# A change to a kernel

A Trainium2 kernel in Tile for eight cores. Each change is traced through the code before it is run; then its result is given, and at the end why.

## The inputs

From the reference program:

~~~python
kernel_name = 'mk_adj_resnorm_d2_adj_r2_1bdeec'
~~~

The reference program's inputs, by name, type and shape, before any split over the cores:

~~~text
x: bfloat16 [32, 256, 128]
adj: bfloat16 [32, 256, 256]
L0_gnn_w_se: bfloat16 [3, 128]
L0_gnn_b_se: bfloat16 [3]
L0_gnn_conv1_w: bfloat16 [128, 128, 1]
L0_gnn_bn1_g: bfloat16 [128]
L0_gnn_bn1_b: bfloat16 [128]
L0_gnn_bn1_m: bfloat16 [128]
L0_gnn_bn1_v: bfloat16 [128]
L0_gnn_conv2_w: bfloat16 [128, 128, 17]
L0_gnn_bn2_g: bfloat16 [128]
L0_gnn_bn2_b: bfloat16 [128]
L0_gnn_bn2_m: bfloat16 [128]
L0_gnn_bn2_v: bfloat16 [128]
L0_gnn_w_msg: bfloat16 [128, 128]
L0_gnn_b_msg: bfloat16 [128]
L0_gnn_w_ih: bfloat16 [384, 256]
L0_gnn_b_ih: bfloat16 [384]
L0_gnn_w_hh: bfloat16 [384, 128]
L0_gnn_b_hh: bfloat16 [384]
L1_gnn_eps: bfloat16 [1]
L1_gnn_W1: bfloat16 [128, 256]
L1_gnn_b1: bfloat16 [256]
L1_gnn_W2: bfloat16 [256, 128]
L1_gnn_b2: bfloat16 [128]
~~~

## The kernel

This version passes the check below.

~~~python
import numpy as np
import concourse.bass as bass
import concourse.tile as tile
from concourse import mybir
from concourse.libnrt import PhysicalAddress
from concourse.replica_groups import get_dma_mask_from_physical, logical_to_physical_core_id
BF = mybir.dt.bfloat16
F32 = mybir.dt.float32
AF = mybir.ActivationFunctionType
OP = mybir.AluOpType
EPS = 1e-5
NB = 4
P = 128
NT = 9
def input_shard_spec():
    eight = ("core_a", "core_b", "hbm")
    return {"x": (eight, None, None), "adj": (eight, None, None)}
def _dist_masks():
    rows = {
        0: (1, 0, 0, 0, 2, 0, 0, 0),
        1: (0, 1, 0, 0, 0, 0, 0, -1),
        2: (0, 1, -1, 0, 0, 0, 0, -1),
        3: (0, 0, 0, 1, 0, -1, 0, 0),
        4: (0, 0, 0, 1, 0, -1, 1, 0),
    }
    m = np.zeros((P, 8), np.float32)
    for p in range(P):
        m[p] = rows.get((p % 32) // 3, 0)
    return m
def kernel(tc: tile.TileContext, ins: dict, outs: list) -> None:
    nc = tc.nc
    pe, act, dve, pool, sp = nc.tensor, nc.scalar, nc.vector, nc.gpsimd, nc.sync
    out = outs[0][:]
    ins = {k: v[:] for k, v in ins.items()}
    E_ = mybir.EngineType
    with (
        tc.sbuf_pool(name="sb", bufs=1) as sb,
        tc.sbuf_pool(name="wk", bufs=4) as wk,
        tc.psum_pool(name="ps", bufs=8) as ps,
        tc.manual_schedule(engines={E_.PE, E_.Activation, E_.DVE, E_.Pool}),
    ):
        def bank(dt=F32):
            return ps.tile([P, 512 if dt == F32 else 1024], dt, name="bank", tag="bank")
        x_nat = sb.tile([P, NB, 2, P], BF, name="x_nat")
        adj_nat = sb.tile([P, NB, 2, 256], BF, name="adj_nat")
        c2_nat = sb.tile([P, P, 17], BF, name="c2_nat")
        c1_nat = sb.tile([P, P], BF, name="c1_nat")
        wmsg_nat = sb.tile([P, P], BF, name="wmsg_nat")
        wih_nat = sb.tile([P, 3, 256], BF, name="wih_nat")
        whh_nat = sb.tile([P, 3, P], BF, name="whh_nat")
        w1 = sb.tile([P, 256], BF, name="w1")
        w2 = sb.tile([P, 2, P], BF, name="w2")
        wse_nat = sb.tile([3, P], BF, name="wse_nat")
        vec_vg = sb.tile([4, P], BF, name="vec_vg")
        vec_mb = [sb.tile([2, P], BF, name=f"vec_mb{i}") for i in range(2)]
        vec_b = sb.tile([8, P], BF, name="vec_b")
        bmsg = sb.tile([1, P], BF, name="bmsg")
        b2 = sb.tile([1, P], BF, name="b2")
        eps_bc = sb.tile([P, 1], BF, name="eps_bc")
        masks = sb.tile([P, 8], F32, name="masks")
        masks_dram = nc.inline_tensor(_dist_masks(), name="dist_masks")
        every = sb.tile([P, NB, 8, 256], BF, name="every")
        outt = sb.tile([P, NB, 2, P], BF, name="outt")
        xv = ins["x"].rearrange("b (p j) d -> p b j d", j=2)
        av = ins["adj"].rearrange("b (p j) m -> p b j m", j=2)
        bn = lambda i, n: ins[f"L0_gnn_bn{i}_{n}"].unsqueeze(0)
        sp.dma_start(out=x_nat[:, 0:2], in_=xv[:, 0:2])
        sp.dma_start(out=x_nat[:, 2:4], in_=xv[:, 2:4])
        sp.dma_start(out=c1_nat[:], in_=ins["L0_gnn_conv1_w"].rearrange("o i k -> o (i k)"))
        sp.dma_start(out=vec_mb[0][0:1, :], in_=bn(1, "m"))
        sp.dma_start(out=vec_mb[0][1:2, :], in_=bn(1, "b"))
        sp.dma_start(out=wse_nat[:], in_=ins["L0_gnn_w_se"])
        sp.dma_start(out=c2_nat[:], in_=ins["L0_gnn_conv2_w"])
        sp.dma_start(out=masks[:], in_=masks_dram[:, :])
        sp.dma_start(out=adj_nat[:, 0:2], in_=av[:, 0:2])
        sp.dma_start(out=adj_nat[:, 2:4], in_=av[:, 2:4])
        sp.dma_start(out=wmsg_nat[:], in_=ins["L0_gnn_w_msg"])
        sp.dma_start(out=bmsg[:], in_=ins["L0_gnn_b_msg"].unsqueeze(0))
        sp.dma_start(out=wih_nat[:], in_=ins["L0_gnn_w_ih"].rearrange("(g p) c -> p g c", p=P))
        sp.dma_start(out=whh_nat[:], in_=ins["L0_gnn_w_hh"].rearrange("(g p) c -> p g c", p=P))
        sp.dma_start(out=w1[:], in_=ins["L1_gnn_W1"])
        sp.dma_start(out=w2[:], in_=ins["L1_gnn_W2"].rearrange("(k p) d -> p k d", p=P))
        sp.dma_start(out=b2[:], in_=ins["L1_gnn_b2"].unsqueeze(0))
        sp.dma_start(out=eps_bc[:], in_=ins["L1_gnn_eps"].unsqueeze(0).partition_broadcast(P))
        zeros = sb.tile([P, 512], BF, name="zeros")
        ident_f = sb.tile([P, P], F32, name="ident_f")
        ident = sb.tile([P, P], BF, name="ident")
        cent2 = sb.tile([P, P], BF, name="cent2")
        cent = sb.tile([P, P], BF, name="cent")
        centm = sb.tile([P, P], BF, name="centm")
        ones = sb.tile([1, P], BF, name="ones")
        mhalf = sb.tile([P, 8], F32, name="mhalf")
        root_eps = sb.tile([P, 1], F32, name="root_eps")
        hpad = sb.tile([P, 3, NB, 136], BF, name="hpad")
        wse_rep = sb.tile([P, 32], BF, name="wse_rep")
        pool.memset(ident_f[:], 0.0)
        pool.dma_start(out=vec_vg[0:1, :], in_=bn(1, "v"))
        pool.affine_select(
            out=ident_f[:], in_=ident_f[:], compare_op=OP.not_equal, fill=1.0, base=0,
            pattern=[[-1, P]], channel_multiplier=1,
        )
        pool.dma_start(out=vec_vg[1:2, :], in_=bn(2, "v"))
        pool.dma_start(out=vec_vg[2:3, :], in_=bn(1, "g"))
        pool.dma_start(out=vec_vg[3:4, :], in_=bn(2, "g"))
        pool.dma_start(out=vec_b[0:3, :], in_=ins["L0_gnn_b_ih"].rearrange("(g p) -> g p", p=P))
        pool.dma_start(out=vec_b[3:6, :], in_=ins["L0_gnn_b_hh"].rearrange("(g p) -> g p", p=P))
        pool.dma_start(out=vec_b[6:8, :], in_=ins["L1_gnn_b1"].rearrange("(g p) -> g p", p=P))
        pool.dma_start(out=vec_mb[1][0:1, :], in_=bn(2, "m"))
        pool.dma_start(out=vec_mb[1][1:2, :], in_=bn(2, "b"))
        dve.memset(zeros[:], 0.0)
        dve.memset(mhalf[:], -0.5)
        dve.memset(root_eps[:], (EPS / P) ** 0.5)
        dve.memset(ones[:], 1.0)
        dve.memset(hpad[:, :, :, 0:4], 0.0)
        dve.memset(hpad[:, :, :, 132:136], 0.0)
        dve.memset(wse_rep[:], 0.0)
        dve.tensor_copy(ident[:], ident_f[:])
        dve.tensor_scalar(cent2[:], ident_f[:], 2.0, -2.0 / P, op0=OP.mult, op1=OP.add)
        dve.tensor_scalar(centm[:], ident_f[:], -1.0, 1.0 / P, op0=OP.mult, op1=OP.add)
        dve.tensor_scalar(cent[:], ident_f[:], -1.0 / P, None, op0=OP.add)
        for b in range(NB):
            dve.memset(every[:, b, 1:8].rearrange("p r f -> p (r f)").bitcast(F32), 0.0)
        def warm(n):
            t = bank()
            for _ in range(n):
                pe.matmul(t[:], zeros[:, 0:P], zeros[:], start=True, stop=True)
        warm(5)
        xT = sb.tile([P, NB, 2, P], BF, name="xT")
        xTb = xT[:].rearrange("p b j n -> p b (j n)")
        for h in range(2):
            t = bank(BF)
            for k in range(4):
                b, j = 2 * h + k // 2, k % 2
                pe.transpose(t[:, k * P : (k + 1) * P], x_nat[:, b, j, :], ident[:])
            dst = xT[:, 2 * h : 2 * h + 2].rearrange("p b j n -> p (b j n)")
            if h == 0:
                act.copy(dst, t[:, 0:512])
            else:
                dve.tensor_copy(dst, t[:, 0:512])
        c1T = sb.tile([P, P], BF, name="c1T")
        t = bank(BF)
        pe.transpose(t[:, 0:P], c1_nat[:], ident[:])
        pe.transpose(t[:, P : P + 3], wse_nat[:], ident[0:3, 0:3])
        dve.tensor_copy(c1T[:], t[:, 0:P])
        dve.tensor_copy(
            wse_rep[:, 0:15].rearrange("p (r c) -> p r c", c=3),
            t[:, P : P + 3].unsqueeze(1).to_broadcast([P, 5, 3]),
        )
        vg = sb.tile([P, 4], F32, name="vg")
        bns = sb.tile([P, 2], F32, name="bns")
        s_ps = bank()
        for b in range(NB):
            pe.matmul(s_ps[32 * b : 32 * b + 32, 0:256], wse_rep[:], xTb[:, b], start=True, stop=True)
        c1_ps = []
        for h in range(2):
            t = bank()
            pe.matmul(t[:], c1T[:], xT[:, 2 * h : 2 * h + 2].rearrange("p b j n -> p (b j n)"), start=True, stop=True)
            c1_ps.append(t)
        t = bank(BF)
        pe.transpose(t[:, 0:4], vec_vg[:], ident[0:4, 0:4])
        dve.tensor_scalar(bns[:], t[:, 0:2], EPS, None, op0=OP.add)
        dve.tensor_copy(vg[:], t[:, 0:4])
        pool.tensor_tensor(bns[:], bns[:], mhalf[:, 0:2], op=OP.pow)
        warm(2)
        dve.tensor_tensor(bns[:], bns[:], vg[:, 2:4], op=OP.mult)
        diag2 = sb.tile([P, P], BF, name="diag2")
        dve.tensor_scalar(diag2[:], ident[:], bns[:, 1:2], None, op0=OP.mult)
        bnt = [sb.tile([P, 1], F32, name=f"bnt{i}") for i in range(2)]
        def shift(i):
            mb = sb.tile([P, 2], F32, name=f"mb{i}")
            t = bank(BF)
            pe.transpose(t[:, 0:2], vec_mb[i][:], ident[0:2, 0:2])
            dve.tensor_copy(mb[:], t[:, 0:2])
            dve.tensor_tensor(bnt[i][:], mb[:, 0:1], bns[:, i : i + 1], op=OP.mult)
            dve.tensor_tensor(bnt[i][:], mb[:, 1:2], bnt[i][:], op=OP.subtract)
        shift(0)
        sh = sb.tile([P, 256], BF, name="sh")
        q = sb.tile([P, 256], F32, name="q")
        qhi = sb.tile([P, 256], BF, name="qhi")
        tl = sb.tile([P, 256], F32, name="tl")
        tr = sb.tile([P, 256], F32, name="tr")
        L = sb.tile([P, 256], BF, name="L")
        R = sb.tile([P, 256], BF, name="R")
        mk = lambda i: masks[:, i : i + 1]
        dve.tensor_copy(sh[:], s_ps[:, 0:256])
        dve.tensor_tensor(q[:], sh[:], sh[:], op=OP.mult)
        pool.tensor_scalar(tl[:], sh[:], mk(0), mk(3), op0=OP.mult, op1=OP.add)
        pool.tensor_scalar(tr[:], sh[:], mk(4), mk(7), op0=OP.mult, op1=OP.add)
        dve.tensor_tensor(qhi[:], sh[:], sh[:], op=OP.mult)
        for h in range(2):
            tv = c1_ps[h][:].rearrange("p (b j n) -> p j b n", b=2, j=2)
            act.activation(
                hpad[:, 0:2, 2 * h : 2 * h + 2, 4:132], tv, AF.Relu, bias=bnt[0][:], scale=bns[:, 0:1]
            )
        dve.scalar_tensor_tensor(tl[:], q[:], mk(1), tl[:], op0=OP.mult, op1=OP.add)
        dve.scalar_tensor_tensor(tr[:], q[:], mk(5), tr[:], op0=OP.mult, op1=OP.add)
        dve.scalar_tensor_tensor(L[:], qhi[:], mk(2), tl[:], op0=OP.mult, op1=OP.add)
        dve.scalar_tensor_tensor(R[:], qhi[:], mk(6), tr[:], op0=OP.mult, op1=OP.add)
        for h in range(2):
            bs = slice(2 * h, 2 * h + 2)
            dve.tensor_tensor(hpad[:, 2, bs, 4:132], hpad[:, 0, bs, 4:132], hpad[:, 1, bs, 4:132], op=OP.add)
        E = sb.tile([P, NT, P], BF, name="E")
        D0 = sb.tile([P, NT, P], BF, name="D0")
        D1 = sb.tile([P, NT, P], BF, name="D1")
        O = sb.tile([P, 8, P], BF, name="O")
        for taps, dst in (((0, 2, 4, 6), E[:, 0:4]), ((8, 10, 12, 14), E[:, 4:8]),
                          ((16,), E[:, 8:9]), ((1, 3, 5, 7), O[:, 0:4]), ((9, 11, 13, 15), O[:, 4:8])):
            t = bank()
            for n, k in enumerate(taps):
                pe.matmul(
                    t[:, n * P : (n + 1) * P], c2_nat[:, :, k], diag2[:], start=n == 0, stop=n == len(taps) - 1
                )
            act.copy(dst.rearrange("p k o -> p (k o)"), t[:, 0 : len(taps) * P])
        adjT = sb.tile([P, NB, 2, 256], BF, name="adjT")
        AM = sb.tile([P, NB, 2, 256], BF, name="AM")
        adj_ps = []
        for h in range(2):
            t = bank(BF)
            for bb in range(2):
                b = 2 * h + bb
                for i in range(2):
                    for j in range(2):
                        pe.transpose(
                            t[:, bb * 512 + i * 256 + j * P :][:, 0:P],
                            adj_nat[:, b, j, :].rearrange("p (q i) -> p i q", i=2)[:, i, :], ident[:],
                        )
            adj_ps.append(t)
        def evac_adj(h):
            dve.tensor_copy(adjT[:, 2 * h : 2 * h + 2].rearrange("p b i n -> p (b i n)"), adj_ps[h][:])
        A = sb.tile([P, NB, 2, 256], BF, name="A")
        for b in range(NB):
            t = bank()
            rows = slice(32 * b, 32 * b + 32)
            for i in range(2):
                pe.matmul(
                    t[:, 256 * i : 256 * i + 256], L[rows, i * P : (i + 1) * P], R[rows, :], start=True, stop=True,
                    tile_position=(32 * b, 0),
                )
            act.activation(A[:, b].rearrange("p i n -> p (i n)"), t[:], AF.Exp)
        evac_adj(0)
        dve.tensor_tensor(D0[:, 0:8], O[:], E[:, 0:8], op=OP.subtract)
        dve.tensor_scalar(D0[:, 8:9], E[:, 8:9], -1.0, None, op0=OP.mult)
        pool.tensor_tensor(D1[:, 1:9], O[:], E[:, 1:9], op=OP.subtract)
        pool.tensor_scalar(D1[:, 0:1], E[:, 0:1], -1.0, None, op0=OP.mult)
        sg = sb.tile([1, 1], F32, name="sg")
        act.activation(sg[:], mhalf[0:1, 0:1], AF.Sigmoid)
        wmsgT = sb.tile([P, P], BF, name="wmsgT")
        t = bank(BF)
        pe.transpose(t[:, 0:P], wmsg_nat[:], ident[:])
        dve.tensor_copy(wmsgT[:], t[:, 0:P])
        for b in range(2):
            dve.tensor_tensor(AM[:, b], A[:, b], adjT[:, b], op=OP.mult)
        wihT = sb.tile([P, 2, 3, P], BF, name="wihT")
        whhT = sb.tile([P, 3, P], BF, name="whhT")
        msg = sb.tile([P, NB, 2, P], BF, name="msg")
        xnmp = sb.tile([P, NB, 256], BF, name="xnmp")
        xc = sb.tile([P, NB, 256], BF, name="xc")
        def conv_m(h):
            m = bank()
            for k in range(NT):
                pe.matmul(
                    m[:, 0:256], E[:, k, :], hpad[:, 2, 2 * h : 2 * h + 2, k : k + P], start=k == 0, stop=k == NT - 1
                )
            return m
        def conv_u(h, m):
            tm = wk.tile([P, 2, P], BF, name="tm")
            act.copy(tm[:].rearrange("p b n -> p (b n)"), m[:, 0:256])
            u = wk.tile([P, 2, 2, P], BF, name="u")
            for b in range(2):
                pool.tensor_tensor(
                    u[:, b], tm[:, b].unsqueeze(1).to_broadcast([P, 2, P]), xT[:, 2 * h + b], op=OP.add
                )
            return u
        def conv_q(h, q0, j):
            D, src = ((D0, 1), (D1, 0))[j]
            for k in range(NT):
                pe.matmul(
                    q0[:, j * 256 : j * 256 + 256], D[:, k, :], hpad[:, src, 2 * h : 2 * h + 2, k : k + P],
                    start=j == 0 and k == 0, stop=False,
                )
        def conv_end(h, q0, u):
            for j in range(2):
                pe.matmul(q0[:, j * 256 : j * 256 + 256], ident[:], u[:, :, j, :], start=False, stop=j == 1)
            act.activation(
                xc[:, 2 * h : 2 * h + 2].rearrange("p b (j n) -> p j b n", j=2),
                q0[:].rearrange("p (j b n) -> p j b n", j=2, b=2), AF.Relu, bias=bnt[1][:],
            )
        def messages(h):
            t = bank()
            pe.matmul(t[:], ones[:], bmsg[:].unsqueeze(1).to_broadcast([1, 4, P]), start=True, stop=False)
            for k in range(4):
                b, i = 2 * h + k // 2, k % 2
                pe.matmul(t[:, k * P : (k + 1) * P], xT[:, b, i, :], wmsgT[:], start=False, stop=k == 3)
            act.activation(msg[:, 2 * h : 2 * h + 2].rearrange("p b i e -> p (b i e)"), t[:], AF.Relu)
        def pass_messages(h):
            t = bank()
            for bb in range(2):
                b = 2 * h + bb
                for i in range(2):
                    pe.matmul(
                        t[:, bb * 256 : bb * 256 + 256], msg[:, b, i, :], AM[:, b, i, :], start=i == 0, stop=i == 1
                    )
            act.copy(xnmp[:, 2 * h : 2 * h + 2].rearrange("p b n -> p (b n)"), t[:])
        m = conv_m(0)
        messages(0)
        u0 = conv_u(0, m)
        messages(1)
        t = bank(BF)
        for c in range(2):
            for g in range(3):
                pe.transpose(t[:, (c * 3 + g) * P :][:, 0:P], wih_nat[:, g, c * P : (c + 1) * P], ident[:])
        dve.tensor_copy(wihT[:].rearrange("p c g o -> p (c g o)"), t[:, 0 : 6 * P])
        t = bank(BF)
        for g in range(3):
            pe.transpose(t[:, g * P : (g + 1) * P], whh_nat[:, g, :], ident[:])
        dve.tensor_copy(whhT[:].rearrange("p g o -> p (g o)"), t[:, 0 : 3 * P])
        shift(1)
        t = bank(BF)
        pe.transpose(t[:, 0:8], vec_b[:], ident[0:8, 0:8])
        vb = sb.tile([P, 8], F32, name="vb")
        dve.tensor_copy(vb[:], t[:, 0:8])
        brz = sb.tile([P, 2], F32, name="brz")
        dve.tensor_tensor(brz[:], vb[:, 0:2], vb[:, 3:5], op=OP.add)
        dve.tensor_scalar(brz[:, 1:2], brz[:, 1:2], -1.0, None, op0=OP.mult)
        evac_adj(1)
        for b in range(2, 4):
            dve.tensor_tensor(AM[:, b], A[:, b], adjT[:, b], op=OP.mult)
        diag = sb.tile([P, P], BF, name="diag")
        e1 = sb.tile([P, 1], F32, name="e1")
        dve.tensor_scalar(e1[:], eps_bc[:], 1.0, None, op0=OP.add)
        dve.tensor_scalar(diag[:], ident[:], e1[:], None, op0=OP.mult)
        w2c = sb.tile([P, 2, P], BF, name="w2c")
        b2c = sb.tile([1, P], BF, name="b2c")
        wm = sb.tile([P, 3], F32, name="wm")
        dve.reduce_sum(wm[:, 0:2], w2[:], axis=mybir.AxisListType.X)
        dve.reduce_sum(wm[0:1, 2:3], b2[:], axis=mybir.AxisListType.X)
        dve.tensor_scalar(wm[:, 0:2], wm[:, 0:2], 1.0 / P, None, op0=OP.mult)
        dve.tensor_scalar(wm[0:1, 2:3], wm[0:1, 2:3], 1.0 / P, None, op0=OP.mult)
        for k in range(2):
            dve.tensor_scalar(w2c[:, k, :], w2[:, k, :], wm[:, k : k + 1], None, op0=OP.subtract)
        dve.tensor_scalar(b2c[:], b2[:], wm[0:1, 2:3], None, op0=OP.subtract)
        def self_loops(h):
            for i in range(2):
                blk = adjT[:, 2 * h : 2 * h + 2, i, i * P : (i + 1) * P]
                pool.tensor_tensor(blk, blk, diag[:].unsqueeze(1).to_broadcast([P, 2, P]), op=OP.add)
        q0 = bank()
        conv_q(0, q0, 0)
        pass_messages(0)
        conv_q(0, q0, 1)
        conv_end(0, q0, u0)
        self_loops(0)
        gs = {}
        def gates_a(b):
            rg, zn = bank(), bank()
            gs[b] = rg, zn
            r_, g_, z_, n_ = rg[:, 0:256], rg[:, 256:512], zn[:, 0:256], zn[:, 256:512]
            x_, p_ = xTb[:, b], xnmp[:, b]
            pe.matmul(r_, whhT[:, 0, :], x_, start=True, stop=False)
            pe.matmul(g_, whhT[:, 2, :], x_, start=False, stop=False)
            pe.matmul(z_, whhT[:, 1, :], x_, start=True, stop=False)
            pe.matmul(r_, wihT[:, 1, 0, :], p_, start=False, stop=False)
            pe.matmul(z_, wihT[:, 1, 1, :], p_, start=False, stop=False)
            pe.matmul(n_, wihT[:, 1, 2, :], p_, start=False, stop=False)
        def gates_b(b):
            rg, zn = gs[b]
            r_, g_, z_, n_ = rg[:, 0:256], rg[:, 256:512], zn[:, 0:256], zn[:, 256:512]
            c_ = xc[:, b]
            pe.matmul(r_, wihT[:, 0, 0, :], c_, start=False, stop=True)
            pe.matmul(z_, wihT[:, 0, 1, :], c_, start=False, stop=False)
            pe.matmul(n_, wihT[:, 0, 2, :], c_, start=False, stop=True)
            r = wk.tile([P, 256], BF, name="r")
            zc = wk.tile([P, 256], BF, name="zc")
            act.activation(r[:], r_, AF.Sigmoid, bias=brz[:, 0:1])
            act.activation(zc[:], z_, AF.Sigmoid, bias=brz[:, 1:2], scale=-1.0)
            un = wk.tile([P, 256], BF, name="un")
            dve.scalar_tensor_tensor(un[:], g_, vb[:, 5:6], r[:], op0=OP.add, op1=OP.mult)
            xz = wk.tile([P, 256], BF, name="xz")
            dve.tensor_tensor(xz[:], xTb[:, b], zc[:], op=OP.mult)
            gs[b] = n_, un, zc, xz
        def s1(b):
            n_, un, zc, xz = gs[b]
            pe.matmul(n_, ident[:], un[:], start=False, stop=True, skip_group_check=True)
            nn = wk.tile([P, 256], BF, name="nn")
            act.activation(nn[:], n_, AF.Tanh, bias=vb[:, 2:3])
            nz = wk.tile([P, 256], BF, name="nz")
            dve.tensor_tensor(nz[:], nn[:], zc[:], op=OP.mult)
            c = bank()
            for j in range(2):
                cs = slice(j * P, (j + 1) * P)
                pe.matmul(c[:, cs], xT[:, b, j, :], cent2[:], start=j == 0, stop=False)
                pe.matmul(c[:, cs], xz[:, cs], centm[:], start=False, stop=False)
            gs[b] = c, nz
        def rstd(c):
            rs = wk.tile([P, 2], F32, name="rs")
            sq = wk.tile([P, P], BF, name="sq")
            for j in range(2):
                cj = c[:, j * P : (j + 1) * P]
                act.activation(
                    sq[:], cj, AF.Square, bias=root_eps[:], scale=P**-0.5, accum_out=rs[:, j : j + 1]
                )
            pool.tensor_tensor(rs[:], rs[:], mhalf[:, 0:2], op=OP.pow)
            return rs
        def s2(b):
            c, nz = gs[b]
            for j in range(2):
                cs = slice(j * P, (j + 1) * P)
                pe.matmul(c[:, cs], nz[:, cs], cent[:], start=False, stop=j == 1)
            rs = rstd(c)
            x1 = wk.tile([P, 2, P], BF, name="x1")
            dve.tensor_tensor(
                x1[:], c[:, 0:256].rearrange("p (j d) -> p j d", j=2), rs[:].unsqueeze(2).to_broadcast([P, 2, P]),
                op=OP.mult,
            )
            gs[b] = x1
        def s3(b):
            x1 = gs[b]
            ag = bank()
            for i in range(2):
                pe.matmul(ag[:, 0:256], x1[:, i, :], adjT[:, b, i, :], start=i == 0, stop=i == 1)
            hT = wk.tile([P, 256], BF, name="hT")
            act.copy(hT[:], ag[:, 0:256])
            o = bank()
            pe.matmul(
                o[:, 0:256], ones[:], b2c[:].unsqueeze(1).to_broadcast([1, 2, P]), start=True, stop=False
            )
            pe.matmul(o[:, 0:256], ident[:], x1[:].rearrange("p j d -> p (j d)"), start=False, stop=False)
            gs[b] = hT, o
        def s4(b):
            hT, o = gs[b]
            h1 = wk.tile([P, 2, 256], BF, name="h1")
            for k in range(2):
                t1 = bank()
                pe.matmul(t1[:, 0:256], w1[:, k * P : (k + 1) * P], hT[:], start=True, stop=True)
                if k == 0:
                    act.activation(h1[:, k, :], t1[:, 0:256], AF.Relu, bias=vb[:, 6:7])
                else:
                    dve.tensor_scalar(h1[:, k, :], t1[:, 0:256], vb[:, 7:8], 0.0, op0=OP.add, op1=OP.max)
            gs[b] = h1, o
        def s5(b):
            h1, o = gs[b]
            for k in range(2):
                for j in range(2):
                    pe.matmul(
                        o[:, j * P : (j + 1) * P], h1[:, k, j * P : (j + 1) * P], w2c[:, k, :],
                        start=False, stop=k == 1 and j == 1,
                    )
            rs = rstd(o)
            dve.tensor_tensor(
                outt[:, b], o[:, 0:256].rearrange("p (j d) -> p j d", j=2),
                rs[:].unsqueeze(2).to_broadcast([P, 2, P]), op=OP.mult,
            )
        ov = out.rearrange("(r b) (p j) d -> b p r (j d)", b=NB, j=2)
        def gather(cc, b):
            for arm in tc.SwitchCoreId([E_.Pool], n=128):
                r = arm.logical % 8
                first = arm.logical - r
                phys = [logical_to_physical_core_id(first + k) for k in range(8)]
                masks_in = [get_dma_mask_from_physical(p, phys[0]) for p in phys[1:]]
                root = PhysicalAddress.from_phys(phys[0])
                if r:
                    cc.remote_dma(
                        every[:, b, r, :], outt[:, b].rearrange("p j d -> p (j d)"), remote_sem=cc.sems[b],
                        pid=root.pnc, routing_id=root.rid, dma_engine_mask=masks_in[r - 1],
                    )
                else:
                    cc.wait_entry_barrier(synchronizes=[every[:, b]])
                    cc.wait_inc(cc.sems[b], sum(m.bit_count() for m in masks_in), acquire=[every[:, b]])
            sp.dma_start(out=ov[b][:, 0, :], in_=outt[:, b].rearrange("p j d -> p (j d)"))
            sp.dma_start(out=ov[b][:, 1:8, :], in_=every[:, b, 1:8, :])
        with tc.collective(replica_groups=[list(range(8))], shared_outs=[every[:]], sems=NB) as cc:
            gates_a(0)
            gates_b(0)
            gates_a(1)
            gates_b(1)
            m = conv_m(1)
            u1 = conv_u(1, m)
            s1(0)
            q1 = bank()
            conv_q(1, q1, 0)
            s1(1)
            s2(0)
            conv_q(1, q1, 1)
            s2(1)
            pass_messages(1)
            self_loops(1)
            conv_end(1, q1, u1)
            s3(0)
            gates_a(2)
            s4(0)
            s3(1)
            gates_b(2)
            gates_a(3)
            s5(0)
            s4(1)
            gates_b(3)
            s5(1)
            s1(2)
            s1(3)
            s2(2)
            gather(cc, 0)
            s2(3)
            gather(cc, 1)
            s3(2)
            s4(2)
            s3(3)
            s5(2)
            s4(3)
            s5(3)
            gather(cc, 2)
            gather(cc, 3)
~~~

## The check

Each version is built for the chip and then run in the instruction-level simulator with its race detector on. The run must end, and the outputs must be finite and agree with the reference within bounds. A version can fail by a data race, a semaphore race, a deadlock, NaN or inf, wrong values, a read of memory that it has not written, or a refusal by the build. The simulator fills memory that was never written with NaN and refuses most reads of bytes that still belong to an earlier tile. Tile gives a tile its slot at its first write; tiles of one tag take their slots in the order in which the code first writes them, while other ready work may be reordered; a deadlock over slots is found when the kernel is built.

## Change 1, to the kernel above

~~~diff
--- before.py
+++ after.py
@@ -55,7 +55,7 @@
         vec_mb = [sb.tile([2, P], BF, name=f"vec_mb{i}") for i in range(2)]
         vec_b = sb.tile([8, P], BF, name="vec_b")
         bmsg = sb.tile([1, P], BF, name="bmsg")
-        b2 = sb.tile([1, P], BF, name="b2")
+        b2 = sb.tile([P, P], BF, name="b2")
         eps_bc = sb.tile([P, 1], BF, name="eps_bc")
         masks = sb.tile([P, 8], F32, name="masks")
         masks_dram = nc.inline_tensor(_dist_masks(), name="dist_masks")
@@ -80,12 +80,11 @@
         sp.dma_start(out=whh_nat[:], in_=ins["L0_gnn_w_hh"].rearrange("(g p) c -> p g c", p=P))
         sp.dma_start(out=w1[:], in_=ins["L1_gnn_W1"])
         sp.dma_start(out=w2[:], in_=ins["L1_gnn_W2"].rearrange("(k p) d -> p k d", p=P))
-        sp.dma_start(out=b2[:], in_=ins["L1_gnn_b2"].unsqueeze(0))
+        sp.dma_start(out=b2[:], in_=ins["L1_gnn_b2"].unsqueeze(0).partition_broadcast(P))
         sp.dma_start(out=eps_bc[:], in_=ins["L1_gnn_eps"].unsqueeze(0).partition_broadcast(P))
         zeros = sb.tile([P, 512], BF, name="zeros")
         ident_f = sb.tile([P, P], F32, name="ident_f")
         ident = sb.tile([P, P], BF, name="ident")
-        cent2 = sb.tile([P, P], BF, name="cent2")
         cent = sb.tile([P, P], BF, name="cent")
         centm = sb.tile([P, P], BF, name="centm")
         ones = sb.tile([1, P], BF, name="ones")
@@ -115,11 +114,10 @@
         dve.memset(hpad[:, :, :, 132:136], 0.0)
         dve.memset(wse_rep[:], 0.0)
         dve.tensor_copy(ident[:], ident_f[:])
-        dve.tensor_scalar(cent2[:], ident_f[:], 2.0, -2.0 / P, op0=OP.mult, op1=OP.add)
         dve.tensor_scalar(centm[:], ident_f[:], -1.0, 1.0 / P, op0=OP.mult, op1=OP.add)
         dve.tensor_scalar(cent[:], ident_f[:], -1.0 / P, None, op0=OP.add)
-        for b in range(NB):
-            dve.memset(every[:, b, 1:8].rearrange("p r f -> p (r f)").bitcast(F32), 0.0)
+        def clear(b):
+            pool.memset(every[:, b, 1:8].rearrange("p r f -> p (r f)").bitcast(F32), 0.0)
         def warm(n):
             t = bank()
             for _ in range(n):
@@ -148,19 +146,22 @@
         )
         vg = sb.tile([P, 4], F32, name="vg")
         bns = sb.tile([P, 2], F32, name="bns")
+        warm(1)
         s_ps = bank()
         for b in range(NB):
             pe.matmul(s_ps[32 * b : 32 * b + 32, 0:256], wse_rep[:], xTb[:, b], start=True, stop=True)
+        t = bank(BF)
+        pe.transpose(t[:, 0:4], vec_vg[:], ident[0:4, 0:4])
+        dve.tensor_scalar(bns[:], t[:, 0:2], EPS, None, op0=OP.add)
+        dve.tensor_copy(vg[:], t[:, 0:4])
+        pool.tensor_tensor(bns[:], bns[:], mhalf[:, 0:2], op=OP.pow)
+        clear(0)
+        clear(1)
         c1_ps = []
         for h in range(2):
             t = bank()
             pe.matmul(t[:], c1T[:], xT[:, 2 * h : 2 * h + 2].rearrange("p b j n -> p (b j n)"), start=True, stop=True)
             c1_ps.append(t)
-        t = bank(BF)
-        pe.transpose(t[:, 0:4], vec_vg[:], ident[0:4, 0:4])
-        dve.tensor_scalar(bns[:], t[:, 0:2], EPS, None, op0=OP.add)
-        dve.tensor_copy(vg[:], t[:, 0:4])
-        pool.tensor_tensor(bns[:], bns[:], mhalf[:, 0:2], op=OP.pow)
         warm(2)
         dve.tensor_tensor(bns[:], bns[:], vg[:, 2:4], op=OP.mult)
         diag2 = sb.tile([P, P], BF, name="diag2")
@@ -330,15 +331,15 @@
         dve.tensor_scalar(e1[:], eps_bc[:], 1.0, None, op0=OP.add)
         dve.tensor_scalar(diag[:], ident[:], e1[:], None, op0=OP.mult)
         w2c = sb.tile([P, 2, P], BF, name="w2c")
-        b2c = sb.tile([1, P], BF, name="b2c")
+        b2c = sb.tile([P, P], BF, name="b2c")
         wm = sb.tile([P, 3], F32, name="wm")
         dve.reduce_sum(wm[:, 0:2], w2[:], axis=mybir.AxisListType.X)
-        dve.reduce_sum(wm[0:1, 2:3], b2[:], axis=mybir.AxisListType.X)
+        dve.reduce_sum(wm[:, 2:3], b2[:], axis=mybir.AxisListType.X)
         dve.tensor_scalar(wm[:, 0:2], wm[:, 0:2], 1.0 / P, None, op0=OP.mult)
-        dve.tensor_scalar(wm[0:1, 2:3], wm[0:1, 2:3], 1.0 / P, None, op0=OP.mult)
+        dve.tensor_scalar(wm[:, 2:3], wm[:, 2:3], 1.0 / P, None, op0=OP.mult)
         for k in range(2):
             dve.tensor_scalar(w2c[:, k, :], w2[:, k, :], wm[:, k : k + 1], None, op0=OP.subtract)
-        dve.tensor_scalar(b2c[:], b2[:], wm[0:1, 2:3], None, op0=OP.subtract)
+        dve.tensor_scalar(b2c[:], b2[:], wm[:, 2:3], None, op0=OP.subtract)
         def self_loops(h):
             for i in range(2):
                 blk = adjT[:, 2 * h : 2 * h + 2, i, i * P : (i + 1) * P]
@@ -349,6 +350,8 @@
         conv_q(0, q0, 1)
         conv_end(0, q0, u0)
         self_loops(0)
+        clear(2)
+        clear(3)
         gs = {}
         def gates_a(b):
             rg, zn = bank(), bank()
@@ -375,7 +378,7 @@
             un = wk.tile([P, 256], BF, name="un")
             dve.scalar_tensor_tensor(un[:], g_, vb[:, 5:6], r[:], op0=OP.add, op1=OP.mult)
             xz = wk.tile([P, 256], BF, name="xz")
-            dve.tensor_tensor(xz[:], xTb[:, b], zc[:], op=OP.mult)
+            dve.scalar_tensor_tensor(xz[:], zc[:], -2.0, xTb[:, b], op0=OP.add, op1=OP.mult)
             gs[b] = n_, un, zc, xz
         def s1(b):
             n_, un, zc, xz = gs[b]
@@ -387,8 +390,7 @@
             c = bank()
             for j in range(2):
                 cs = slice(j * P, (j + 1) * P)
-                pe.matmul(c[:, cs], xT[:, b, j, :], cent2[:], start=j == 0, stop=False)
-                pe.matmul(c[:, cs], xz[:, cs], centm[:], start=False, stop=False)
+                pe.matmul(c[:, cs], xz[:, cs], centm[:], start=j == 0, stop=False)
             gs[b] = c, nz
         def rstd(c):
             rs = wk.tile([P, 2], F32, name="rs")
@@ -420,13 +422,11 @@
             hT = wk.tile([P, 256], BF, name="hT")
             act.copy(hT[:], ag[:, 0:256])
             o = bank()
-            pe.matmul(
-                o[:, 0:256], ones[:], b2c[:].unsqueeze(1).to_broadcast([1, 2, P]), start=True, stop=False
-            )
-            pe.matmul(o[:, 0:256], ident[:], x1[:].rearrange("p j d -> p (j d)"), start=False, stop=False)
-            gs[b] = hT, o
+            x1b = wk.tile([P, 2, P], BF, name="x1b")
+            pool.tensor_tensor(x1b[:], x1[:], b2c[:].unsqueeze(1).to_broadcast([P, 2, P]), op=OP.add)
+            gs[b] = hT, o, x1b
         def s4(b):
-            hT, o = gs[b]
+            hT, o, x1b = gs[b]
             h1 = wk.tile([P, 2, 256], BF, name="h1")
             for k in range(2):
                 t1 = bank()
@@ -435,6 +435,7 @@
                     act.activation(h1[:, k, :], t1[:, 0:256], AF.Relu, bias=vb[:, 6:7])
                 else:
                     dve.tensor_scalar(h1[:, k, :], t1[:, 0:256], vb[:, 7:8], 0.0, op0=OP.add, op1=OP.max)
+            pe.matmul(o[:, 0:256], ident[:], x1b[:].rearrange("p j d -> p (j d)"), start=True, stop=False)
             gs[b] = h1, o
         def s5(b):
             h1, o = gs[b]
@@ -472,26 +473,26 @@
             gates_b(0)
             gates_a(1)
             gates_b(1)
+            s1(0)
             m = conv_m(1)
             u1 = conv_u(1, m)
-            s1(0)
+            s1(1)
+            s2(0)
             q1 = bank()
             conv_q(1, q1, 0)
-            s1(1)
-            s2(0)
+            s2(1)
             conv_q(1, q1, 1)
-            s2(1)
+            conv_end(1, q1, u1)
+            s3(0)
             pass_messages(1)
             self_loops(1)
-            conv_end(1, q1, u1)
-            s3(0)
+            s3(1)
+            s4(0)
             gates_a(2)
-            s4(0)
-            s3(1)
             gates_b(2)
+            s4(1)
+            s5(0)
             gates_a(3)
-            s5(0)
-            s4(1)
             gates_b(3)
             s5(1)
             s1(2)
@@ -503,8 +504,8 @@
             s3(2)
             s4(2)
             s3(3)
+            s4(3)
             s5(2)
-            s4(3)
             s5(3)
             gather(cc, 2)
             gather(cc, 3)
~~~

### Trace

1. The hunks in the diff's order.
   - `b2` grows from `[1, P]` to `[P, P]`, and its load gains `partition_broadcast(P)`.
   - `cent2` is removed, both the tile and its writer.
   - The `every` memsets move from DVE to Pool as `clear(b)`: `clear(0)` and `clear(1)` after the `pow`, `clear(2)` and `clear(3)` after `self_loops(0)`.
   - `warm(1)` is added before `s_ps`, taking one more `bank` tile.
   - The `vec_vg` transpose and `bns` work move ahead of `c1_ps`.
   - `b2c` becomes `[P, P]`; `wm` column 2 spans all partitions.
   - `xz` becomes `(zc - 2) * x`, and `s1` drops the `cent2` matmul, so `centm` carries `start=j == 0`.
   - `s3` replaces two matmuls into `o` with a Pool add into a new tag `x1b`; `s4` writes `o` first, with `start=True`.
   - The order inside the collective changes.

2. Names. Does anything still read `cent2`? Its only reader was the removed matmul in `s1`. `ones` keeps its reader in `messages`. `clear` is defined before its first call. `t` is rebound by the `vec_vg` transpose, but `c1_ps` is appended inside its own loop, and both `bns` and `vg` read the transposed `t` before that loop rebinds it.

3. Shapes of the bias path. `b2` is now read as `[128, 128]`. `reduce_sum(wm[:, 2:3], b2[:])` yields `[128, 1]` in F32; the scaling writes the same column; `b2c` subtracts it as a per-partition scalar. All 128 partitions of `b2` are written by the broadcast load, whose source may repeat. The form `unsqueeze(0).partition_broadcast(P)` is already used for `eps_bc`, with one element per partition; here the source is `[1, 128]`. How the builder treats the middle shape is not printed. Broadcast, it gives 128 x 128 elements, matching the destination.

4. Does the gate algebra hold? Before: `x·2C - (x·zc)·C`, with C the centring matrix, `cent2` = 2C and `centm` = -C. Now `xz = (zc - 2)x`, and `xz·(-C) = (2 - zc)x·C`, the same value. The diagonal of `centm`, -127/128, and its off-diagonal, 1/128, are exact in bf16. The new rounding is that of `(zc - 2)x` to bf16, about 2^-9 relative, comparable with the bf16 roundings already around it. The operands are `zc` and `xTb[:, b]`, both SBUF starting at partition 0, with an immediate scalar, so the two-input quadrant hazard does not arise.

5. PSUM flags of `c`. For j=0 the matmul on columns 0..127 has `start=True` and clears the bits of the whole bank. For j=1, columns 128..255 have `start=False` on clear bits, so they are overwritten. `s2` then adds `nz·cent` to both halves with their bits set. As the Trainium skill's PSUM page describes, a first matmul clears the bank and later ones add or overwrite by the bit, which is exactly this pattern.

6. PSUM flags of `o`. The first write is now in `s4`: `o[:, 0:256]`, `ident`, `x1b`, `start=True`. `s5` adds four matmuls with `start=False`, all later in PE order. Value: x1 + b2c + h1·w2c, as before, with x1 + b2c rounded once to bf16. The bank belongs to one tile, so no other group clears it.

7. Is `x1b` legal and written in time? Pool reads `x1` and `b2c`, both SBUF, and writes SBUF; PSUM is not touched. `b2c` is written by DVE before the collective. The PE read in `s4(b)` follows the write in `s3(b)`, with the edge tracked through the tile. Four instances use four slots, so none is reused.

8. Slots of `bank`, 8 in all, counted by first write to last access in code order. Early: `s_ps`, the two `c1_ps` tiles and one temporary make 4. After `gates_a(0)`: rg0, zn0. After `gates_b(1)`: zn0, zn1. `s1(0)`: c0, zn1, then `m` makes 3. After `s1(1)`: c0, c1. After `s2(0)`: c1, then q1 makes 2. `conv_end` frees q1. `s4(0)` takes two t1 and then o0, one held at a time. `gates_a(2)` holds o0, rg2, zn2. `s4(1)` holds o0, o1, zn2 and two t1, so 5. `gates_a(3)` after `s5(0)`: o1, zn2, rg3, zn3. The tail has `s1(2)`, `s1(3)` with c2, c3; then `s4(3)` has o2 and one t1 or o3. No point reaches 8.
   The delayed first write of `o` also raises the question of order against t1: the code writes t1 twice before `o`, and each t1 is released by its evacuation, which does not need `o`.

9. Other `wk` tags. Each per-batch tag has four instances for four slots. `rs` and `sq` have eight uses, but each pair ends within its own `s2` or `s5`, before the reuse. `u` and `tm` have two each.

10. Reordered reads. `gates_a(2)` reads `xnmp[:, 2]`, written by `pass_messages(1)` earlier. `gates_b(2)` reads `xc[:, 2]`, written by `conv_end(1, ...)` earlier. `s3(0)` and `s3(1)` read `adjT[:, 0:2]`, finished by `self_loops(0)`. `s3(2)` follows `self_loops(1)`. `AM[:, 2:4]` was read from `adjT` before `self_loops(1)`. `s4(0)` and `s4(1)` each follow their own `s3`.

11. The clears. Could a peer's write reach `every` before its memset? All four `clear` calls stand before `with tc.collective(... shared_outs=[every[:]])`, and `every` is declared there as shared. The root waits on the entry barrier with `synchronizes=[every[:, b]]`. The memset covers 7·256 bf16 = 1792 elements, 896 F32, 4-byte aligned. `gather` reads `every[:, b, 1:8]`, the cleared rows, on every core.

12. Pool blocking. On the root, `wait_inc` in `gather(1)` now stands before the `x1b` adds of batches 2 and 3. Can that form a cycle? The awaited sends need peers' `outt[:, 0]` and `outt[:, 1]`, done by `s5(0)` and `s5(1)` before the gathers in code. A peer's Pool does not wait for the root's batch 2 or 3. The wait only delays, as it already did for the `pow` in `s5(2)`.

13. Space. `b2` and `b2c` already span 256 bytes per partition as one-row tiles. `cent2` frees 256 bytes; `x1b` adds 4·512 = 2048 bytes. Growth is small.

14. Weighing. No step found an unwritten read, an overfull tag, a changed sum or an unordered pair. The riskiest new access is the PE read of `x1b` together with the late first write of `o`; it is closed by the `pool.tensor_tensor(x1b[:], ...)` line in `s3` and by `start=True` in `s4`. Small doubt remains over the 128-wide `partition_broadcast` shape and the extra bf16 rounding. The forecast is a pass.

Verdict before the run: it passes the check (chance of passing: 88 in 100).

### Result

The version passed the check.

## Why change 1 passed

A near version failed with a data race:

~~~text
concourse.bass_interp.WorkerRaceCondition: Worker process crashed during simulation: 1 (exit code 1)
Worker 1 raised bass_rust.RaceCondition: Multi-core race on every_123: prior op issued by core 0, current op issued by core 3 (detected on core 0)
WRITE(every_123) without proper synchronization with prior op WRITE(every_123) which is core 0 Pool instruction #38, but this WRITE is only synchronized with core 0 Pool instructions through #21.
Prior Instruction I-661 :  PL Memset wait:S[DMAHOSTGEN0_88]>=16 out=[dt.float32@every_123_set+2176:[[4096, 128], [1, 896]]] mode=Const constant=0  update:S[Pool_88]++1 layer=timed_kernel
[cut]
~~~

From that version to this one:

~~~diff
--- before.py
+++ after.py
@@ -351,4 +351,6 @@
         conv_end(0, q0, u0)
         self_loops(0)
+        clear(2)
+        clear(3)
         gs = {}
         def gates_a(b):
@@ -495,6 +497,4 @@
             s5(1)
             s1(2)
-            clear(2)
-            clear(3)
             s1(3)
             s2(2)
~~~

The easiest break was the zeroing of `every`, which peers write remotely on the root. The change moves those memsets to Pool, in four `clear(b)` calls. All four stand before `with tc.collective(... shared_outs=[every[:]], sems=NB) as cc:`, the last two directly after `self_loops(0)`.

The near version differs only there: `clear(2)` and `clear(3)` stood inside the block, after `s1(2)`. Its message names core 0's Pool Memset, instruction #38, against core 3's write, which is synchronized with core 0's Pool only through #21. The Memset's offset 2176 in float32 is 2 x 1024 + 128, row 1 of batch 2, and its 896 elements are 7 x 256 / 2, so it is `clear(2)`; core 3's write is likely the `cc.remote_dma` of `gather(cc, 2)`. The deciding rule comes from the message: a peer's write is ordered only after the root's work that its synchronization covers. That this cover ends near the collective's start is likely, from #21 against #38.

On a chip. No chip run of this version is shown, and a pass in the simulator leaves that open.

The trace in hindsight. The forecast was right. Step 11 decided it: it asked whether a peer's write could reach `every` before its memset and answered with the placement before the collective. It did not show what orders the peers, and step 14 then ranked `x1b` and `o` as riskiest, which no run singles out.

Step 12 is false: "The wait only delays". By default `cc.wait_inc` executes nothing and holds no engine; later accesses to `every[:, b]` on that core wait for the count, but it does not hold Pool's `x1b` adds.

Two recounted sums stand: 896 float32 elements and 2048 bytes for `x1b`. Step 8's 5 banks at `s4(1)` is too high by its own rule, harmlessly: in code order each `t1` is read out before the next `t1` or `o` is first written, so at most 3 are held (`o0`, `zn2` and one `t1` or `o1`). The pass settles step 14's doubts over the `partition_broadcast` shape and the bf16 rounding.

To carry over. When initialization of a buffer that peers write remotely is moved, check that every local write of it still stands before the point that the peers' writes are synchronized with, here before the `tc.collective` block.
